# A change to a kernel

A Trainium2 kernel in Tile for eight cores. Each change is traced through the code before it is run; then its result is given, and at the end why.

## The kernel

This version passes the check below.

~~~python
import contextlib
import numpy as np
import ml_dtypes
import concourse.bass as bass
import concourse.tile as tile
from concourse import mybir
from concourse.libnrt import PhysicalAddress, get_dma_mask_from_physical, logical_to_physical_core_id
BF = mybir.dt.bfloat16
F32 = mybir.dt.float32
ACTF = mybir.ActivationFunctionType
OP = mybir.AluOpType
NB = ml_dtypes.bfloat16
C_ID, C_CEN, C_J = 0, 128, 256
KC = 258
C_HM, C_HM2, C_F9, C_E9, C_P0 = 0, 128, 272, 400, 528
KD = 784
CORES = ("core_a", "core_b", "hbm")
def input_shard_spec():
    return {"L0_attn_x": ("core_a", ("core_b", "hbm"), None),
            "L0_ffn_W1": (CORES, None, None), "L0_ffn_W2": (CORES, None, None), "L0_ffn_W3": (CORES, None, None)}
def _const_tables():
    t = np.zeros((128, KC), np.float32)
    u = np.zeros((128, KD), np.float32)
    p = np.arange(128)
    t[:, C_ID:C_ID + 128] = np.eye(128)
    t[:, C_CEN:C_CEN + 128] = np.eye(128) - 1.0 / 128
    t[:, C_J] = 1.0 / 128
    same = (p[:, None] // 8) == (p[None, :] // 8)
    u[:, C_HM:C_HM + 128] = same
    u[:, C_HM2:C_HM2 + 128] = same / 2048.0
    u[:, C_HM2 + 128:C_HM2 + 144] = (p[:, None] // 8 == np.arange(16)[None, :]) / 2048.0
    u[p, C_F9 + p % 8] = 1.0
    u[:, C_E9 + 8] = 1.0
    u[0, C_P0:C_P0 + 128] = 1.0
    u[1, C_P0 + 128:C_P0 + 256] = 1.0
    return t.astype(NB), u.astype(NB)
def _ptabs():
    t = np.zeros((8, 72, 144), np.float32)
    w = np.zeros((8, 3, 520), np.float32)
    for me in range(8):
        for r in range(8):
            if r // 4 != me // 4:
                continue
            for i in range(8):
                t[me, r * 9 + i, i:128:8] = 1.0
            t[me, r * 9 + 8, 128:144] = 1.0
        w[me, 0, :] = 1.0
        w[me, 1, 4] = 1.0 if me % 4 == 0 else 0.0
        w[me, 2, 515] = 1.0 if me % 4 == 3 else 0.0
    return t.astype(NB), w.astype(NB)
def _edge():
    t = np.zeros((8, 128, 5), np.float32)
    h = np.zeros((8, 64, 8), np.float32)
    for me in range(8):
        l, r = me % 4 == 0, me % 4 == 3
        t[me, :, 0] = 0.0 if l else 1.0
        t[me, :, 1] = 0.0 if r else 1.0
        t[me, :, 3:5] = 1e-5
        if l:
            t[me, 0:3, 3] = 1e35
        if r:
            t[me, 125:128, 4] = 1e35
        for i in range(4):
            if not l:
                h[me, (me - 1) * 8 + 4 + i, i] = 1.0
            if not r:
                h[me, (me + 1) * 8 + i, 4 + i] = 1.0
    return t, h.astype(NB)
def kernel(tc, ins, outs):
    nc = tc.nc
    A = lambda k: ins["L0_attn_" + k]
    x_in = A("x")[:, :, :].rearrange("b n c -> (b n) c")
    od = outs[0][:, :, :].rearrange("b n c -> (b n) c")
    c1, c2 = _const_tables()
    t72, tind = _ptabs()
    ctab = nc.inline_tensor(c1, name="ctab")
    dtab = nc.inline_tensor(c2, name="dtab")
    ptab = nc.inline_tensor(t72, name="ptab")
    itab = nc.inline_tensor(tind, name="itab")
    te, th8 = _edge()
    btab = nc.inline_tensor(te, name="btab")
    htab = nc.inline_tensor(th8, name="htab")
    wscr = nc.dram_tensor("wscr", [8, 512], BF)
    with contextlib.ExitStack() as ctx:
        sb = ctx.enter_context(tc.sbuf_pool(name="sb", bufs=1))
        wk = ctx.enter_context(tc.sbuf_pool(name="wk", bufs=10))
        psb = ctx.enter_context(tc.psum_pool(name="psb", bufs=2))
        pex = ctx.enter_context(tc.psum_pool(name="pex", bufs=2))
        pey = ctx.enter_context(tc.psum_pool(name="pey", bufs=2))
        pacc = ctx.enter_context(tc.psum_pool(name="pacc", bufs=1))
        T = lambda name, shape, dt=BF: sb.tile(shape, dt, name=name)
        V, S, P, G, Y = nc.vector, nc.scalar, nc.tensor, nc.gpsimd, nc.sync
        def ring(pool, tag):
            def alloc(dt=F32):
                n = 512 if dt == F32 else 1024
                return pool.tile([128, n], dt, name="ps_" + tag, tag=tag)
            return alloc
        PB, P1, P2 = ring(psb, "b"), ring(pex, "e"), ring(pey, "f")
        turn = [0]
        def PX(dt=F32):
            turn[0] += 1
            return (P1, P2)[turn[0] % 2](dt)
        wall = T("wall", [128, 8, 768])
        all72 = T("all72", [72, 128])
        every = T("every", [128, 7, 2, 256])
        allh = T("allh", [64, 128])
        ctx.enter_context(tc.manual_schedule())
        cc = ctx.enter_context(tc.collective(replica_groups=[list(range(8))], shared_outs=[wall[:], all72[:], every[:], allh[:]], sems=7))
        xa = T("xa", [128, 2, 2, 128])
        bnd = T("bnd", [8, 128])
        hpick = T("hpick", [64, 8])
        edge = T("edge", [128, 5], F32)
        pt72 = T("pt72", [72, 144])
        ind = T("ind", [128, 520])
        con = T("con", [128, KC])
        con2 = T("con2", [128, KD])
        wdB = T("wdB", [128, 128, 3])
        inw = T("inw", [128, 128])
        actw = T("actw", [128, 128])
        qkw = T("qkw", [128, 256])
        wg = T("wg", [128, 128])
        w1o = T("w1o", [128, 2, 128])
        w2o = T("w2o", [128, 2, 128])
        w3o = T("w3o", [128, 256])
        outw = T("outw", [128, 128])
        f1w = T("f1w", [128, 512])
        f2w = T("f2w", [128, 4, 128])
        fc1c = T("fc1c", [128, 4])
        f1bc = T("f1bc", [128, 4], F32)
        qk2 = T("qk2", [128, 256])
        fin2 = T("fin2", [128, 2, 128])
        finb = T("finb", [128, 2, 128], F32)
        ones = T("ones", [128, 264])
        hl = T("hl", [128, 128])
        wtok = T("wtok", [128, 4, 128])
        names = [("cpe1_w", 3), ("cpe1_b", 1), ("dwc_w", 3), ("dwc_b", 1), ("norm1_g", 1), ("norm1_b", 1), ("in_b", 1),
                 ("lepe_w", 3), ("cpe2_w", 3), ("actp_b", 1), ("lepe_b", 1), ("out_b", 1), ("cpe2_b", 1), ("norm2_g", 1), ("norm2_b", 1)]
        at, o = {}, 0
        for n, w in names:
            at[n] = (o, w)
            o += w
        prm = T("prm", [128, o])
        prf = T("prf", [128, o], F32)
        col16 = lambda n: prm[:, at[n][0]:at[n][0] + 1]
        col = lambda n: prf[:, at[n][0]:at[n][0] + 1]
        tap = lambda n, k: prf[:, at[n][0] + k:at[n][0] + k + 1]
        def lp(eng, n):
            o, w = at[n]
            src = A(n)[:, :, :].rearrange("c o k -> c (o k)") if w == 3 else A(n)[:].rearrange("(c o) -> c o", o=1)
            eng.dma_start(out=prm[:, o:o + w], in_=src)
        zz = T("zz", [128, 128])
        epsb = T("epsb", [128, 1], F32)
        warm = T("warm", [128, 1], F32)
        V.memset(zz[:], 0.0)
        V.memset(wg[:], 0.0)
        V.memset(epsb[:], 1e-5)
        Y.dma_start(out=xa[:], in_=x_in.rearrange("(c p j) d -> p c j d", c=2, j=2))
        S.dma_start(out=con[:], in_=ctab[:, :])
        S.dma_start(out=bnd[:], in_=x_in.rearrange("(h r) d -> h r d", r=4)[0:128:127])
        lp(S, "cpe1_w")
        S.activation(out=warm[:], in_=epsb[:], func=ACTF.Sqrt)
        G.dma_start(out=wg[0:8, :], in_=ins["L0_ffn_Wg"][:, :])
        lp(G, "cpe1_b")
        cc.remote_dma_broadcast_einops(allh[:], bnd[:], remote_sem=cc.sems[6], repeat="R p f -> S (R p) f")
        cc.wait_inc(cc.sems[6], 16, acquire=[allh[:]])
        pid = Y.partition_id()
        Y.dma_start(out=hpick[:], in_=htab[bass.ds(pid, 1), :, :].rearrange("o p k -> (o p) k"))
        for n in ("dwc_w", "norm1_b", "in_b"):
            lp(Y, n)
        V.memset(ind[:], 0.0)
        V.memset(qk2[:], 0.0)
        V.memset(qk2[0:2, :], 1.0)
        Y.dma_start(out=wdB[:].rearrange("p c k -> p (c k)"), in_=A("dwc_w")[:, :, :].rearrange("c o k -> (o) (c k)").broadcast_to([128, 384]))
        Y.dma_start(out=inw[:], in_=A("in_w")[:, :])
        Y.dma_start(out=w1o[:], in_=ins["L0_ffn_W1"][:, :, :].rearrange("o (p j) d -> p (o j) d", j=2))
        Y.dma_start(out=w2o[:], in_=ins["L0_ffn_W2"][:, :, :].rearrange("o (p j) d -> p (o j) d", j=2))
        Y.dma_start(out=w3o[:], in_=ins["L0_ffn_W3"][:, :, :].rearrange("o d h -> (o d) h"))
        Y.dma_start(out=edge[:], in_=btab[bass.ds(pid, 1), :, :].rearrange("o p k -> (o p) k"))
        Y.dma_start(out=ind[0:3, :], in_=itab[bass.ds(pid, 1), :, :].rearrange("o p k -> (o p) k"))
        Y.dma_start(out=qkw[:], in_=A("qk_w")[:, :])
        Y.dma_start(out=qk2[0:1, :], in_=A("qk_b")[None, :])
        Y.dma_start(out=con2[:], in_=dtab[:, :])
        Y.dma_start(out=actw[:], in_=A("actp_w")[:, :])
        Y.dma_start(out=pt72[:], in_=ptab[bass.ds(pid, 1), :, :].rearrange("o p k -> (o p) k"))
        lp(Y, "actp_b")
        lp(Y, "lepe_b")
        ident = con[:, C_ID:C_ID + 128]
        cen = con[:, C_CEN:C_CEN + 128]
        half = T("half", [128, 8], F32)
        m1 = T("m1", [128, 1], F32)
        mv = T("mv", [128, 5, 2], F32)
        V.memset(half[:], -0.5)
        V.memset(m1[:], -1.0)
        V.memset(mv[:, 4, :], 1.0)
        V.memset(ones[:], 1.0)
        V.memset(hl[:], 0.0)
        V.memset(wtok[:], 0.0)
        pfs = [pacc.tile([128, 512], F32, name=f"pf{c}") for c in range(2)]
        pfc = [p[:, 0:256] for p in pfs]
        def keep(k):
            for _ in range(k):
                P.matmul(pfc[0][:, 0:128], lhsT=zz[:], rhs=zz[:], start=True, stop=True, skip_group_check=True)
        def diag(D, base, n):
            for k in range(3):
                G.tensor_scalar(out=D[k][:], in0=base, scalar1=tap(n, k), scalar2=1.0, op0=OP.mult, op1=OP.mult)
        D1c, D1, DL, D2c, D2 = ([T(f"{n}{k}", [128, 128]) for k in range(3)] for n in ("D1c", "D1", "DL", "D2c", "D2"))
        keep(19)
        oB = at["lepe_w"][0]
        cx = at["cpe2_w"][0] + 1
        st = T("st", [128, 5, 6], F32)
        sd = T("sd", [128, 5], F32)
        rsb = T("rsb", [128, 5])
        rs0 = T("rs0", [128, 4], F32)
        xr = T("xr", [128, 520])
        xc = T("xc", [128, 520])
        wgT = T("wgT", [128, 8])
        stats = lambda cj: V.bn_stats(out=st[:, cj, :], in_=xa[:, cj // 2, cj % 2, :])
        aggr = lambda cj: V.bn_aggr(out=mv[:, cj, :], in_=st[:, cj, :])
        sqrt = lambda a, b: S.activation(out=sd[:, a:b], in_=mv[:, a:b, 1], func=ACTF.Sqrt, bias=epsb[:])
        def rstd(a, b):
            with nc.allow_low_precision("scale"):
                V.reciprocal(out=rsb[:, a:b], in_=sd[:, a:b])
        def spread0(p, o, cj, n):
            P.matmul(p[:, o:o + n], lhsT=rsb[:, cj:cj + 1].broadcast_to([128, 128]), rhs=ident[:, 0:n], start=True, stop=True, skip_group_check=True)
        stats(0)
        stats(1)
        V.tensor_copy(out=prf[:, 0:3:2], in_=prm[:, 0:3:2])
        V.tensor_scalar(out=prf[:, 1:2], in0=prm[:, 1:2], scalar1=1.0, scalar2=None, op0=OP.add)
        diag(D1c, cen, "cpe1_w")
        for n in ("norm1_g", "dwc_b", "out_b", "lepe_w", "cpe2_w", "cpe2_b", "norm2_g"):
            lp(G, n)
        stats(2)
        aggr(0)
        aggr(1)
        stats(3)
        aggr(2)
        aggr(3)
        for c in range(2):
            pxr = PX(BF)
            for j in range(2):
                P.transpose(pxr[:, j * 128:(j + 1) * 128], xa[:, c, j, :], ident)
            S.copy(out=xr[:, 256 * c:256 * c + 256], in_=pxr[:, 0:256])
        sqrt(0, 2)
        keep(3)
        pca, pcb = PB(), PB()
        P.matmul(pca[:, 0:256], lhsT=cen, rhs=xr[:, 0:256], start=True, stop=True)
        ph, pch = PX(), PX()
        P.matmul(ph[0:8, 0:128], lhsT=hpick[:], rhs=allh[:], start=True, stop=True)
        P.matmul(ph[:, 128:136], lhsT=allh[:], rhs=hpick[:], start=True, stop=True, skip_group_check=True)
        P.matmul(pcb[:, 0:256], lhsT=cen, rhs=xr[:, 256:512], start=True, stop=True)
        rstd(0, 2)
        V.bn_stats(out=st[0:8, 4, :], in_=ph[0:8, 0:128])
        S.copy(out=xc[:, 0:256], in_=pca[:, 0:256])
        sqrt(2, 4)
        S.copy(out=xr[:, 512:520], in_=ph[:, 128:136])
        rstd(2, 4)
        V.bn_aggr(out=mv[0:8, 4, :], in_=st[0:8, 4, :])
        keep(2)
        psa, psc = pfs[1], PB()
        spread0(psa, 0, 0, 128)
        spread0(psa, 128, 1, 128)
        P.matmul(pch[:, 0:8], lhsT=cen, rhs=xr[:, 512:520], start=True, stop=True)
        S.copy(out=xc[:, 256:512], in_=pcb[:, 0:256])
        sqrt(4, 5)
        S.copy(out=xc[:, 512:520], in_=pch[:, 0:8])
        pgt = PX(BF)
        P.transpose(pgt[:, 0:128], wg[:], ident)
        S.copy(out=wgT[:], in_=pgt[:, 0:8])
        keep(2)
        spread0(psc, 0, 2, 128)
        spread0(psc, 128, 3, 128)
        keep(1)
        pb = PX()
        P.matmul(pb[:, 8:16], lhsT=cen, rhs=wgT[:], start=True, stop=True)
        P.matmul(pb[:, 0:1], lhsT=cen, rhs=col16("cpe1_b"), start=True, stop=True)
        xn = T("xn", [128, 1032])
        xnv = [xn[:, 4 + 256 * c:260 + 256 * c].rearrange("q (p j) -> q j p", j=2) for c in range(2)]
        v3 = lambda a: a.rearrange("q (j p) -> q j p", j=2)
        V.tensor_tensor(out=xnv[0], in0=v3(xc[:, 0:256]), in1=v3(psa[:, 0:256]), op=OP.mult)
        rstd(4, 5)
        psh0 = pch[:, 8:16]
        P.matmul(psh0, lhsT=rsb[:, 4:5].broadcast_to([128, 128]), rhs=ident[:, 0:8], start=True, stop=True, skip_group_check=True)
        V.tensor_tensor(out=xnv[1], in0=v3(xc[:, 256:512]), in1=v3(psc[:, 0:256]), op=OP.mult)
        h4 = lambda a: a.rearrange("q (h k) -> q h k", h=2)
        V.tensor_tensor(out=xn[:].rearrange("q (h k) -> q h k", h=2)[:, :, 0:4], in0=h4(xc[:, 512:520]), in1=h4(psh0), op=OP.mult)
        for k in range(3):
            S.activation(out=D1[k][:], in_=ident, func=ACTF.Identity, scale=tap("cpe1_w", k))
        bb = T("bb", [128, 16], F32)
        wgc = T("wgc", [128, 16])
        V.tensor_copy(out=bb[:, 0:1], in_=pb[:, 0:1])
        V.tensor_copy(out=wgc[:, 0:8], in_=pb[:, 8:16])
        hf = T("hf", [128, 5], F32)
        V.tensor_scalar(out=hf[:], in0=prm[:, 4:9], scalar1=0.5, scalar2=None, op0=OP.mult)
        V.tensor_tensor(out=wgc[:, 8:16], in0=pb[:, 8:16], in1=wgc[:, 0:8], op=OP.subtract)
        V.reciprocal(out=rs0[:], in_=sd[:, 0:4])
        wsum = T("wsum", [128, 1], F32)
        V.reduce_sum(out=wsum[:], in_=hf[:, 0:3], axis=mybir.AxisListType.X)
        inwk = [T(f"inwk{k}", [128, 128]) for k in range(3)]
        wmine = T("wmine", [128, 768])
        pw12 = PX(BF)
        for j in range(2):
            P.transpose(pw12[:, j * 128:(j + 1) * 128], w1o[:, j, :], ident)
        for j in range(2):
            P.transpose(pw12[:, 256 + j * 128:384 + j * 128], w2o[:, j, :], ident)
        S.copy(out=wmine[:, 0:512], in_=pw12[:, 0:512])
        ch1 = [(1, 262), (263, 256)]
        ycs = T("ycs", [128, 520])
        sq = T("sq", [128, 520])
        py1 = []
        def conv1(ci):
            c0, n = ch1[ci]
            py = PB()
            py1.append(py)
            for k in range(3):
                P.matmul(py[:, 0:n], lhsT=D1c[k][:], rhs=xn[:, c0 - 1 + k:c0 - 1 + k + n], start=(k == 0), stop=(k == 2))
            S.activation(out=sq[:, c0:c0 + n], in_=py[:, 0:n], func=ACTF.Square, bias=bb[:, 0:1])
        conv1(0)
        pbi = PX()
        P.matmul(pbi[:, 0:1], lhsT=inw[:], rhs=col16("norm1_b"), start=True, stop=True)
        V.tensor_tensor(out=bb[:, 1:2], in0=pbi[:, 0:1], in1=col16("in_b"), op=OP.add)
        pw3 = PX(BF)
        w3v = w3o[:].rearrange("d (p j) -> d j p", j=2)
        for j in range(2):
            P.transpose(pw3[:, j * 128:(j + 1) * 128], w3v[:, j, :], ident)
        V.tensor_copy(out=wmine[:, 512:768], in_=pw3[:, 0:256])
        V.tensor_tensor(out=inwk[0][:], in0=inw[:], in1=wdB[:, :, 0], op=OP.mult)
        cc.remote_dma_broadcast_einops(wall[:], wmine[:], remote_sem=cc.sems[0], repeat="R p f -> S p R f")
        cc.wait_inc(cc.sems[0], 16, acquire=[wall[:]])
        conv1(1)
        pg = PX()
        for cj in range(4):
            P.matmul(pg[:, cj * 16:cj * 16 + 16], lhsT=xr[:, cj * 128:cj * 128 + 128], rhs=wgc[:], start=True, stop=True)
        lg2 = T("lg2", [128, 4, 16], F32)
        V.tensor_copy(out=lg2[:].rearrange("p a b -> p (a b)"), in_=pg[:, 0:64])
        lg = T("lg", [128, 4, 8], F32)
        srt = T("srt", [128, 4, 8], F32)
        s12 = T("s12", [128, 4], F32)
        dl = T("dl", [128, 4, 8], F32)
        msk = T("msk", [128, 4, 8], F32)
        th = T("th", [128, 4, 8], F32)
        G.tensor_scalar(out=hl[:, 0:1], in0=bb[:, 1:2], scalar1=wsum[:], scalar2=hf[:, 3:4], op0=OP.mult, op1=OP.add)
        G.tensor_scalar(out=hl[:, 1:3], in0=hf[:, 0:3:2], scalar1=bb[:, 1:2], scalar2=-1.0, op0=OP.mult, op1=OP.mult)
        for k in range(1, 3):
            G.tensor_tensor(out=inwk[k][:], in0=inw[:], in1=wdB[:, :, k], op=OP.mult)
        G.tensor_tensor(out=lg[:], in0=lg2[:, :, 0:8], in1=lg2[:, :, 8:16], op=OP.add)
        G.tensor_tensor(out=lg[:], in0=lg[:], in1=rs0[:].unsqueeze(2).broadcast_to([128, 4, 8]), op=OP.mult)
        G.tensor_copy(out=prf[:, oB:oB + 6], in_=prm[:, oB:oB + 6])
        G.tensor_copy(out=prf[:, 3:11], in_=prm[:, 3:11])
        diag(DL, ident, "lepe_w")
        G.tensor_scalar(out=prf[:, cx:cx + 1], in0=prf[:, cx:cx + 1], scalar1=1.0, scalar2=1.0, op0=OP.add, op1=OP.mult)
        xn1 = T("xn1", [128, 520])
        xi = T("xi", [128, 520])
        act = T("act", [128, 520])
        def var_cols(sqt, pc):
            pv = PX()
            for i, (c, a, b) in enumerate(pc):
                P.matmul(pv[:, i:i + 1], lhsT=sqt[:, c:c + 128], rhs=con[:, C_J:C_J + 1], start=True, stop=True)
            return pv
        def spread(rr, pc, alloc):
            pB = alloc()
            o = 0
            for i, (c, a, b) in enumerate(pc):
                P.matmul(pB[:, o:o + b - a], lhsT=rr[:, i:i + 1].broadcast_to([128, 128]), rhs=ident[:, a:b], start=True, stop=True)
                o += b - a
            return pB, o
        pcs = [[(1, 0, 128), (126, 3, 128), (135, 119, 128)], [(263, 0, 125), (388, 0, 3), (391, 0, 128)]]
        sds = [T(f"sd1{ci}", [128, 3], F32) for ci in range(2)]
        rrs = [T(f"rr1{ci}", [128, 3]) for ci in range(2)]
        def ln1_sd(ci):
            pv = var_cols(sq, pcs[ci])
            S.activation(out=sds[ci][:], in_=pv[:, 0:3], func=ACTF.Sqrt, bias=edge[:, 3 + ci:4 + ci])
        def ln1_y(ci):
            c0, n = ch1[ci]
            V.tensor_scalar(out=ycs[:, c0:c0 + n], in0=py1[ci][:, 0:n], scalar1=bb[:, 0:1], scalar2=hf[:, 4:5], op0=OP.add, op1=OP.mult)
        def ln1_rr(ci):
            with nc.allow_low_precision("scale"):
                V.reciprocal(out=rrs[ci][:], in_=sds[ci][:])
        pBs = []
        def ln1_mul(ci):
            c0, n = ch1[ci]
            V.tensor_tensor(out=xn1[:, c0:c0 + n], in0=ycs[:, c0:c0 + n], in1=pBs[ci][:, 0:n], op=OP.mult)
        ch3 = [(3, 258), (261, 256)]
        lep = T("lep", [128, 520])
        sho = T("sho", [128, 520])
        def conv(D, src, ci, p):
            c0, n = ch3[ci]
            for k in range(3):
                P.matmul(p[:, 0:n], lhsT=D[k][:], rhs=src[:, c0 - 1 + k:c0 - 1 + k + n], start=(k == 0), stop=(k == 2))
        def conv_out(p, dst, ci, bias):
            c0, n = ch3[ci]
            S.activation(out=dst[:, c0:c0 + n], in_=p[:, 0:n], func=ACTF.Identity, bias=bias)
        conv(D1, xn, 0, pfs[1])
        ln1_sd(0)
        ln1_y(0)
        keep(2)
        ln1_sd(1)
        ln1_rr(0)
        S.activation(out=warm[:], in_=epsb[:], func=ACTF.Tanh)
        keep(2)
        pBs.append(spread(rrs[0], pcs[0], PX)[0])
        pr6 = PX(BF)
        P.transpose(pr6[:, 0:128], hl[:], ident)
        psh = PB()
        conv(D1, xn, 1, psh)
        ln1_y(1)
        ln1_rr(1)
        xib = T("xib", [128, 128])
        V.tensor_copy(out=xib[:], in_=pr6[:, 0:128])
        ln1_mul(0)
        pBs.append(spread(rrs[1], pcs[1], PX)[0])
        xiv = xi[:, 4:516].rearrange("q (c p j) -> q c j p", c=2, j=2)
        kt = T("kt", [128, 4, 128])
        vt = T("vt", [128, 4, 128])
        chx = [(2, 260), (262, 256)]
        pxs = []
        thx = []
        def xi_mm(ci):
            c0, n = chx[ci]
            px = PX()
            P.matmul(px[:, 0:n], lhsT=xib[:], rhs=ind[:, c0:c0 + n], start=True, stop=False)
            for k in range(3):
                P.matmul(px[:, 0:n], lhsT=inwk[k][:], rhs=xn1[:, c0 - 1 + k:c0 - 1 + k + n], start=False, stop=(k == 2))
            pxs.append(px)
            t = wk.tile([128, 264], BF, name="thx")
            thx.append(t)
            S.activation(out=t[:, 0:n], in_=px[:, 0:n], func=ACTF.Tanh)
        def xi_mul(ci):
            c0, n = chx[ci]
            V.scalar_tensor_tensor(out=xi[:, c0:c0 + n], in0=thx[ci][:, 0:n], scalar=1.0, in1=pxs[ci][:, 0:n], op0=OP.add, op1=OP.mult)
            c = 2 if ci == 0 else 516
            G.tensor_scalar(out=xi[:, c:c + 2], in0=xi[:, c:c + 2], scalar1=edge[:, ci:ci + 1], scalar2=1.0, op0=OP.mult, op1=OP.mult)
        V.tensor_tensor(out=bb[:, 11:12], in0=col16("cpe1_b"), in1=col16("out_b"), op=OP.add)
        conv_out(psh, sho, 1, bb[:, 11:12])
        xi_mm(0)
        ln1_mul(1)
        for cj in range(4):
            V.max(out=srt[:, cj, :], in_=lg[:, cj, :])
        V.tensor_tensor(out=s12[:], in0=srt[:, :, 0], in1=srt[:, :, 1], op=OP.add)
        V.tensor_tensor(out=msk[:], in0=lg[:], in1=srt[:, :, 1:2].broadcast_to([128, 4, 8]), op=OP.is_ge)
        xi_mul(0)
        xi_mm(1)
        V.scalar_tensor_tensor(out=dl[:], in0=s12[:].unsqueeze(2).broadcast_to([128, 4, 8]), scalar=-0.5, in1=lg[:], op0=OP.mult, op1=OP.add)
        xi_mul(1)
        conv_out(pfs[1], sho, 0, bb[:, 11:12])
        S.activation(out=th[:], in_=dl[:], func=ACTF.Tanh)
        V.scalar_tensor_tensor(out=wtok[:, :, 0:8], in0=th[:], scalar=1.0, in1=msk[:], op0=OP.add, op1=OP.mult)
        diag(D2c, cen, "cpe2_w")
        diag(D2, ident, "cpe2_w")
        G.tensor_copy(out=prf[:, oB + 6:oB + 11], in_=prm[:, oB + 6:oB + 11])
        for c in (3, 516):
            G.tensor_scalar(out=sho[:, c:c + 1], in0=sho[:, c:c + 1], scalar1=edge[:, c // 516:c // 516 + 1], scalar2=1.0, op0=OP.mult, op1=OP.mult)
        pks = []
        ek = T("ek", [128, 512])
        ktf = kt[:].rearrange("p a b -> p (a b)")
        vtf = vt[:].rearrange("p a b -> p (a b)")
        def k_mm(c):
            pk = PX()
            for j in range(2):
                o = j * 128
                P.matmul(pk[:, o:o + 128], lhsT=xiv[:, c, j, :], rhs=qkw[:, 128:256], start=True, stop=False)
                P.matmul(pk[:, o:o + 128], lhsT=ones[:, 0:128], rhs=qk2[:, 128:256], start=False, stop=True)
            pks.append(pk)
            S.activation(out=ek[:, 256 * c:256 * c + 256], in_=pk[:, 0:256], func=ACTF.Exp, bias=m1[:])
        def k_out(c):
            V.scalar_tensor_tensor(out=ktf[:, 256 * c:256 * c + 256], in0=ek[:, 256 * c:256 * c + 256], scalar=1.0, in1=pks[c][:, 0:256], op0=OP.min, op1=OP.max)
        pvt = PB(BF)
        pw = PX(BF)
        wT = T("wT", [128, 512])
        wB = T("wB", [128, 8, 512])
        def v_tr(c):
            for j in range(2):
                P.transpose(pvt[:, (2 * c + j) * 128:(2 * c + j + 1) * 128], xiv[:, c, j, :], ident)
        q = T("q", [128, 520])
        def q_mm(ci, pq):
            c0, n = ch3[ci]
            P.matmul(pq[:, 0:n], lhsT=qkw[:, 0:128], rhs=xi[:, c0:c0 + n], start=True, stop=False)
            P.matmul(pq[:, 0:n], lhsT=qk2[:, 0:128], rhs=ones[:, 0:n], start=False, stop=True)
            eq = wk.tile([128, 264], BF, name="eq")
            S.activation(out=eq[:, 0:n], in_=pq[:, 0:n], func=ACTF.Exp, bias=m1[:])
            return lambda: V.scalar_tensor_tensor(out=q[:, c0:c0 + n], in0=eq[:, 0:n], scalar=1.0, in1=pq[:, 0:n], op0=OP.min, op1=OP.max)
        k_mm(0)
        q0 = q_mm(0, PB())
        k_mm(1)
        k_out(0)
        for c in range(2):
            v_tr(c)
        V.tensor_copy(out=vtf[:], in_=pvt[:, 0:512])
        k_out(1)
        for cj in range(4):
            P.transpose(pw[:, cj * 128:(cj + 1) * 128], wtok[:, cj, :], ident)
        S.mul(out=wT[:].rearrange("e (c p j) -> e c j p", c=2, j=2), in_=pw[:, 0:512].rearrange("e (c j p) -> e c j p", c=2, j=2), mul=0.25)
        for e in range(1, 8):
            Y.dma_start(out=wB[:, e, :], in_=wT[e:e + 1, :].unsqueeze(1).broadcast_to([1, 128, 512]))
        xo = xn[:, 4:516]
        xws = [T(f"xw{e}", [128, 512]) for e in range(8)]
        def xw_p(e):
            p = P2()
            P.matmul(p[:], lhsT=con2[:, C_P0 + 128 * e:C_P0 + 128 * e + 128], rhs=wT[:], start=True, stop=True)
            return lambda: V.tensor_tensor(out=xws[e][:], in0=xo, in1=p[:], op=OP.mult)
        ggs = {}
        s1s = {}
        def p1(i):
            e, j = i // 2, i % 2
            p = P1()
            P.matmul(p[:], lhsT=wall[:, e, j * 128:(j + 1) * 128], rhs=xo, start=True, stop=True)
            s1s[i] = wk.tile([128, 512], BF, name="s1")
            S.activation(out=s1s[i][:], in_=p[:], func=ACTF.Silu)
        q1 = q_mm(1, pfs[1])
        lp(Y, "norm2_b")
        Y.dma_start(out=outw[:], in_=A("out_w")[:, :])
        Y.dma_start(out=f1w[:], in_=A("fc1_w")[:, :])
        Y.dma_start(out=fc1c[:], in_=A("fc1_b")[:].rearrange("(k p) -> p k", p=128))
        Y.dma_start(out=f2w[:], in_=A("fc2_w")[:, :].rearrange("(k p) d -> p k d", p=128))
        Y.dma_start(out=fin2[:, 0, :], in_=A("cpe2_b")[None, :].broadcast_to([128, 128]))
        Y.dma_start(out=fin2[:, 1, :], in_=A("fc2_b")[None, :].broadcast_to([128, 128]))
        pkv = P1()
        pc9 = pfs[0][:, 256:384]
        for cj in range(4):
            P.matmul(pkv[:, 0:128], lhsT=vt[:, cj, :], rhs=kt[:, cj, :], start=(cj == 0), stop=(cj == 3))
        for cj in range(4):
            P.matmul(pc9, lhsT=con2[:, C_E9:C_E9 + 128], rhs=kt[:, cj, :], start=(cj == 0), stop=False, skip_group_check=True)
        xw0 = xw_p(0)
        q0()
        kvm = T("kvm", [128, 128])
        V.tensor_tensor(out=kvm[:], in0=pkv[:, 0:128], in1=con2[:, C_HM:C_HM + 128], op=OP.mult)
        q1()
        P.matmul(pc9, lhsT=con2[:, C_F9:C_F9 + 128], rhs=kvm[:], start=False, stop=True, skip_group_check=True)
        p1(0)
        mine9 = T("mine9", [9, 128])
        V.tensor_copy(out=mine9[:], in_=pfs[0][0:9, 256:384])
        cc.remote_dma_broadcast_einops(all72[:], mine9[:], remote_sem=cc.sems[1], repeat="R p f -> S (R p) f")
        cc.wait_inc(cc.sems[1], 16, acquire=[all72[:]])
        xw0()
        p1(1)
        pls = [PB(), PB()]
        conv(DL, xi, 0, pls[0])
        conv_out(pls[0], lep, 0, col("lepe_b"))
        def xw(e, eng):
            eng.tensor_tensor(out=xws[e][:], in0=xo, in1=wB[:, e, :], op=OP.mult)
        def p2(i, cs=(0, 1)):
            e, j = i // 2, i % 2
            a, b = 256 * cs[0], 256 * cs[-1] + 256
            p = P2()
            P.matmul(p[:, 0:b - a], lhsT=wall[:, e, 256 + j * 128:384 + j * 128], rhs=xws[e][:, a:b], start=True, stop=True)
            if i not in ggs:
                ggs[i] = wk.tile([128, 512], BF, name="gg")
            return lambda: V.tensor_tensor(out=ggs[i][:, a:b], in0=s1s[i][:, a:b], in1=p[:, 0:b - a], op=OP.mult)
        def pf_mm(i, cs=(0, 1)):
            e, j = i // 2, i % 2
            gv = ggs[i][:].rearrange("q (c p j) -> q c j p", c=2, j=2)
            for c, t in [(c, t) for c in cs for t in range(2)]:
                P.matmul(pfc[c][:, t * 128:t * 128 + 128], lhsT=gv[:, c, t, :], rhs=wall[:, e, 512 + j * 128:640 + j * 128],
                         start=(i == 0 and t == 0), stop=(i == 15), skip_group_check=True)
        ahead = [3]
        def step(i, more=1):
            p2(i)()
            if i > 1:
                pf_mm(i - 2)
            for _ in range(more):
                if ahead[0] < 16:
                    p1(ahead[0])
                    ahead[0] += 1
        kvb = T("kvb", [128, 144])
        a3 = T("a3", [128, 520])
        x2 = T("x2", [128, 520])
        qz = T("qz", [128, 520])
        xcs = T("xcs", [128, 512])
        sq2 = T("sq2", [128, 512])
        xn2 = T("xn2", [128, 512])
        hT = T("hT", [128, 2, 2, 2, 256])
        pcd = [[(3, 0), (131, 0), (133, 126)], [(261, 0), (389, 0)]]
        def act_mm(ci):
            c0, n = ch3[ci]
            pa = P1()
            P.matmul(pa[:, 0:n], lhsT=actw[:], rhs=xn1[:, c0:c0 + n], start=True, stop=True)
            S.activation(out=act[:, c0:c0 + n], in_=pa[:, 0:n], func=ACTF.Silu, bias=bb[:, 2:3], scale=2.0)
        rze = T("rze", [128, 5, 128])
        dn = T("dn", [128, 80], F32)
        rz = T("rz", [128, 80])
        def den_mm():
            pd = pfs[1][:, 400:480]
            for i, (c, a) in enumerate(pcd[0] + pcd[1]):
                P.matmul(pd[:, 16 * i:16 * i + 16], lhsT=q[:, c:c + 128], rhs=kvb[:, 128:144], start=True, stop=True, skip_group_check=True)
            V.tensor_scalar(out=dn[:], in0=pd, scalar1=1e-6, scalar2=None, op0=OP.add)
        def den_rec():
            with nc.allow_low_precision("scale"):
                V.reciprocal(out=rz[:], in_=dn[:])
        def den_out():
            V.tensor_copy(out=rze[:].rearrange("p m (h d) -> p (m h) d", d=8), in_=rz[:].unsqueeze(2).broadcast_to([128, 80, 8]))
        def scale_q(ci):
            c0, n = ch3[ci]
            pz = PB()
            o = 0
            for i, (c, a) in enumerate(pcd[ci]):
                P.matmul(pz[:, o:o + 128 - a], lhsT=rze[:, 3 * ci + i, :], rhs=ident[:, a:128], start=True, stop=True)
                o += 128 - a
            V.tensor_tensor(out=qz[:, c0:c0 + n], in0=q[:, c0:c0 + n], in1=pz[:, 0:n], op=OP.mult)
        def lepe_attn(ci):
            c0, n = ch3[ci]
            pl = PB()
            P.matmul(pl[:, 0:n], lhsT=ident, rhs=lep[:, c0:c0 + n], start=True, stop=False)
            P.matmul(pl[:, 0:n], lhsT=kvb[:, 0:128], rhs=qz[:, c0:c0 + n], start=False, stop=True)
            V.tensor_tensor(out=a3[:, c0:c0 + n], in0=act[:, c0:c0 + n], in1=pl[:, 0:n], op=OP.mult)
        def out_proj(ci):
            c0, n = ch3[ci]
            p = PB()
            P.matmul(p[:, 0:n], lhsT=outw[:], rhs=a3[:, c0:c0 + n], start=True, stop=True)
            V.tensor_tensor(out=x2[:, c0:c0 + n], in0=sho[:, c0:c0 + n], in1=p[:, 0:n], op=OP.add)
        def conv2():
            pys = [PB(), PB()]
            for c in range(2):
                for k in range(3):
                    P.matmul(pys[c][:, 0:256], lhsT=D2c[k][:], rhs=x2[:, 3 + 256 * c + k:3 + 256 * c + k + 256], start=(k == 0), stop=(k == 2))
            for func, dst in ((ACTF.Square, sq2), (ACTF.Identity, xcs)):
                for c in range(2):
                    S.activation(out=dst[:, 256 * c:256 * c + 256], in_=pys[c][:, 0:256], func=func, bias=bb[:, 3:4])
        rr2 = {}
        pc2 = [[(256 * c, 0, 128), (256 * c + 128, 0, 128)] for c in range(2)]
        def ln2a():
            pv = PB()
            for i in range(4):
                P.matmul(pv[:, i:i + 1], lhsT=sq2[:, 128 * i:128 * i + 128], rhs=con[:, C_J:C_J + 1], start=True, stop=True)
            for k in range(4):
                P.matmul(pv[:, 4 + k:5 + k], lhsT=f1w[:, k * 128:(k + 1) * 128], rhs=col16("norm2_b"), start=True, stop=True)
            vv = T("vv", [128, 4], F32)
            V.tensor_scalar(out=vv[:], in0=pv[:, 0:4], scalar1=1e-5, scalar2=None, op0=OP.add)
            V.tensor_tensor(out=f1bc[:], in0=pv[:, 4:8], in1=fc1c[:], op=OP.add)
            rr = T("rr2", [128, 4])
            G.tensor_tensor(out=rr[:], in0=vv[:], in1=half[:, 0:4], op=OP.pow)
            for c in range(2):
                rr2[c] = rr[:, 2 * c:2 * c + 2]
        def ln2b(c):
            pB, o = spread(rr2[c], pc2[c], PB)
            V.tensor_tensor(out=xn2[:, 256 * c:256 * c + 256], in0=xcs[:, 256 * c:256 * c + 256], in1=pB[:, 0:256], op=OP.mult)
        f1g = T("f1g", [128, 512])
        phs = {}
        psos = []
        def fc1(c, h, alloc):
            ph = alloc()
            phs[c, h] = ph
            for i in range(2):
                k = 2 * h + i
                P.matmul(ph[:, 256 * i:256 * i + 256], lhsT=f1g[:, k * 128:(k + 1) * 128], rhs=xn2[:, 256 * c:256 * c + 256], start=True, stop=True)
        def gelu(c, h):
            for i in range(2):
                k = 2 * h + i
                S.activation(out=hT[:, c, h, i, :], in_=phs[c, h][:, 256 * i:256 * i + 256], func=ACTF.Gelu, bias=f1bc[:, k:k + 1])
        tg = T("tg", [128, 512])
        so = T("so", [128, 512])
        ob = T("ob", [128, 512])
        def s_pre(c, alloc):
            psos.append(alloc())
            pso = psos[c]
            for j in range(2):
                o = pso[:, j * 128:(j + 1) * 128]
                for k in range(3):
                    b0 = 3 + 256 * c + k
                    P.matmul(o, lhsT=x2[:, b0:b0 + 256].rearrange("q (p j) -> q j p", j=2)[:, j, :], rhs=D2[k][:], start=(j == 0 and k == 0), stop=False, skip_group_check=True)
        def s_post(c, ks=range(4)):
            pso = psos[c]
            for k in ks:
                for j in range(2):
                    P.matmul(pso[:, j * 128:(j + 1) * 128], lhsT=hT[:, c, k // 2, k % 2, :].rearrange("q (p j) -> q j p", j=2)[:, j, :], rhs=f2w[:, k, :],
                             start=False, stop=(k == 3), skip_group_check=True)
        def s_out(c):
            V.tensor_tensor(out=so[:, 256 * c:256 * c + 256], in0=finb[:].rearrange("p j d -> p (j d)"), in1=psos[c][:, 0:256], op=OP.add)
        def own(c):
            Y.dma_start(out=od[256 * c:256 * c + 256, :].rearrange("(p j) d -> p j d", j=2),
                        in_=ob[:, 256 * c:256 * c + 256].rearrange("p (j d) -> p j d", j=2))
        def gather():
            for arm in tc.SwitchCoreId([mybir.EngineType.Pool, mybir.EngineType.SP], n=128):
                r = arm.logical % 8
                base = arm.logical - r
                phys = [logical_to_physical_core_id(base + i, arm.node_id_4) for i in range(8)]
                mask = [get_dma_mask_from_physical(phys[i], phys[0]) for i in range(8)]
                far = [m != mask[0] for m in mask]
                if r:
                    to = PhysicalAddress.from_phys(phys[0], node_id=arm.node_id_4)
                    for c in range(2):
                        cc.remote_dma(every[:, r - 1, c, :], ob[:, 256 * c:256 * c + 256], remote_sem=cc.sems[2 + 2 * c + far[r]],
                                      pid=to.pnc, routing_id=to.rid, dma_engine_mask=mask[r])
                else:
                    for c in range(2):
                        for f in range(2):
                            ranks = [i for i in range(1, 8) if far[i] == f]
                            runs = [(a, b) for a in ranks for b in ranks if b >= a and a - 1 not in ranks and b + 1 not in ranks
                                    and all(k in ranks for k in range(a, b))]
                            if not ranks:
                                continue
                            cc.wait_inc(cc.sems[2 + 2 * c + f], sum(bin(mask[i]).count("1") for i in ranks),
                                        acquire=[every[:, a - 1:b, c, :] for a, b in runs])
                            for a, b in runs:
                                Y.dma_start(out=od[512:4096, :].rearrange("(r c p j) d -> c p r (j d)", c=2, j=2, r=7)[c][:, a - 1:b, :],
                                            in_=every[:, a - 1:b, c, :])
        def fin(c):
            h = slice(256 * c, 256 * c + 256)
            tmp = wk.tile([128, 256], BF, name="tmp")
            us = wk.tile([128, 256], BF, name="us")
            S.activation(out=tg[:, h], in_=pfc[c], func=(ACTF.Tanh, ACTF.Silu)[c], scale=(1.0, 2.0)[c])
            last = lambda: V.tensor_tensor(out=ob[:, h], in0=tmp[:], in1=xa[:, c, :, :].rearrange("p j d -> p (j d)"), op=OP.add)
            if c == 0:
                return (lambda: V.tensor_tensor(out=us[:], in0=so[:, h], in1=pfc[c], op=OP.mult),
                        lambda: V.scalar_tensor_tensor(out=tmp[:], in0=tg[:, h], scalar=1.0, in1=us[:], op0=OP.add, op1=OP.mult), last)
            return (lambda: V.tensor_tensor(out=tmp[:], in0=tg[:, h], in1=so[:, h], op=OP.mult), last)
        xw(1, G)
        xw(2, G)
        xw(3, G)
        pb2 = pfs[0][:, 384:386]
        P.matmul(pb2[:, 0:1], lhsT=actw[:], rhs=col16("norm1_b"), start=True, stop=True)
        P.matmul(pb2[:, 1:2], lhsT=cen, rhs=col16("cpe2_b"), start=True, stop=True)
        V.tensor_tensor(out=bb[:, 2:3], in0=pb2[:, 0:1], in1=col("actp_b"), op=OP.add)
        V.tensor_copy(out=bb[:, 3:4], in_=pb2[:, 1:2])
        p2(0)()
        pe = pfs[1][:, 256:400]
        P.matmul(pe, lhsT=all72[:], rhs=pt72[:], start=True, stop=True, skip_group_check=True)
        V.tensor_tensor(out=kvb[:], in0=pe, in1=con2[:, C_HM2:C_HM2 + 144], op=OP.mult)
        p1(2)
        p2(1)()
        conv(DL, xi, 1, pls[1])
        conv_out(pls[1], lep, 1, col("lepe_b"))
        p1(3)
        den_mm()
        den_rec()
        den_out()
        p1(4)
        g2 = p2(2)
        pf_mm(0)
        act_mm(0)
        g2()
        pf_mm(1)
        act_mm(1)
        p2(3)()
        scale_q(0)
        scale_q(1)
        p1(5)
        p2(4)()
        pf_mm(2)
        p1(6)
        pf_mm(3)
        p1(7)
        p2(5)()
        for c in (3, 516):
            G.tensor_scalar(out=act[:, c:c + 1], in0=act[:, c:c + 1], scalar1=edge[:, c // 516:c // 516 + 1], scalar2=1.0, op0=OP.mult, op1=OP.mult)
        for e in range(4, 8):
            xw(e, G)
        G.tensor_scalar(out=f1g[:], in0=f1w[:], scalar1=col("norm2_g"), scalar2=1.0, op0=OP.mult, op1=OP.mult)
        for j in range(2):
            G.tensor_tensor(out=finb[:, j, :], in0=fin2[:, 0, :], in1=fin2[:, 1, :], op=OP.add)
        lepe_attn(0)
        lepe_attn(1)
        p1(8)
        p1(9)
        pf_mm(4)
        out_proj(0)
        g6 = p2(6)
        out_proj(1)
        g6()
        p1(10)
        ahead[0] = 11
        conv2()
        step(7)
        step(8)
        ln2a()
        step(9, 2)
        step(10)
        ln2b(0)
        ln2b(1)
        step(11)
        fc1(0, 0, PB)
        fc1(0, 1, PB)
        gelu(0, 0)
        gelu(0, 1)
        step(12)
        s_pre(0, P1)
        fc1(1, 0, P1)
        p2(13, (0,))()
        p2(14, (0,))()
        pf_mm(11)
        pf_mm(12)
        p2(15, (0,))()
        fc1(1, 1, PB)
        gelu(1, 0)
        gelu(1, 1)
        p2(13, (1,))()
        s_post(0, (0, 1))
        p2(14, (1,))()
        s_post(0, (2, 3))
        s_out(0)
        pf_mm(13, (0,))
        pf_mm(14, (0,))
        pf_mm(15, (0,))
        f0 = fin(0)
        p2(15, (1,))()
        f0[0]()
        f0[1]()
        f0[2]()
        own(0)
        s_pre(1, PB)
        s_post(1)
        pf_mm(13, (1,))
        s_out(1)
        pf_mm(14, (1,))
        pf_mm(15, (1,))
        for f in fin(1):
            f()
        own(1)
        gather()
~~~

## The check

Each version is built for the chip and then run in the instruction-level simulator with its race detector on. The run must end, and the outputs must be finite and agree with the reference within bounds. A version can fail by a data race, a semaphore race, a deadlock, NaN or inf, wrong values, a read of memory that it has not written, or a refusal by the build. The simulator fills memory that was never written with NaN and refuses most reads of bytes that still belong to an earlier tile. Tile gives a tile its slot at its first write; tiles of one tag take their slots in the order in which the code first writes them, while other ready work may be reordered; a deadlock over slots is found when the kernel is built. The race detector takes semaphore waits and drains, with what follows from them, as order. Queue order serves between TensorE's matmuls and transposes, except in the row-tile case below; on another engine it does not order a compute instruction's write after an earlier compute instruction's read, whatever the distance. It also counts as data races, when nothing orders them, two engines on one PSUM bank and 32-partition quadrant, reads included; two matmuls from different row tiles of one tiling mode into one bank and quadrant; and two Pool instructions in which different Q7 cores both read or both write the same 16 partitions, the cores being counted from each operand's start partition. A wait on an engine's compute instruction covers its earlier compute instructions. Most reads of SBUF or PSUM bytes last written under another tensor's name are refused, padding included.

## Change 1, to the kernel above

~~~diff
--- before.py
+++ after.py
@@ -49,8 +49,7 @@
         w[me, 2, 515] = 1.0 if me % 4 == 3 else 0.0
     return t.astype(NB), w.astype(NB)
 def _edge():
-    t = np.zeros((8, 128, 5), np.float32)
-    h = np.zeros((8, 64, 8), np.float32)
+    t = np.zeros((8, 128, 21), np.float32)
     for me in range(8):
         l, r = me % 4 == 0, me % 4 == 3
         t[me, :, 0] = 0.0 if l else 1.0
@@ -62,10 +61,10 @@
             t[me, 125:128, 4] = 1e35
         for i in range(4):
             if not l:
-                h[me, (me - 1) * 8 + 4 + i, i] = 1.0
+                t[me, 16 + (me - 1) * 2 + i // 2, 5 + 8 * (i % 2) + i] = 1.0
             if not r:
-                h[me, (me + 1) * 8 + i, 4 + i] = 1.0
-    return t, h.astype(NB)
+                t[me, (me + 1) * 2 + i // 2, 5 + 8 * (i % 2) + 4 + i] = 1.0
+    return t
 def kernel(tc, ins, outs):
     nc = tc.nc
     A = lambda k: ins["L0_attn_" + k]
@@ -77,9 +76,8 @@
     dtab = nc.inline_tensor(c2, name="dtab")
     ptab = nc.inline_tensor(t72, name="ptab")
     itab = nc.inline_tensor(tind, name="itab")
-    te, th8 = _edge()
+    te = _edge()
     btab = nc.inline_tensor(te, name="btab")
-    htab = nc.inline_tensor(th8, name="htab")
     wscr = nc.dram_tensor("wscr", [8, 512], BF)
     with contextlib.ExitStack() as ctx:
         sb = ctx.enter_context(tc.sbuf_pool(name="sb", bufs=1))
@@ -103,13 +101,12 @@
         wall = T("wall", [128, 8, 768])
         all72 = T("all72", [72, 128])
         every = T("every", [128, 7, 2, 256])
-        allh = T("allh", [64, 128])
+        allh = T("allh", [32, 256])
         ctx.enter_context(tc.manual_schedule())
         cc = ctx.enter_context(tc.collective(replica_groups=[list(range(8))], shared_outs=[wall[:], all72[:], every[:], allh[:]], sems=7))
         xa = T("xa", [128, 2, 2, 128])
-        bnd = T("bnd", [8, 128])
-        hpick = T("hpick", [64, 8])
-        edge = T("edge", [128, 5], F32)
+        hpick = T("hpick", [32, 16])
+        edge = T("edge", [128, 21], F32)
         pt72 = T("pt72", [72, 144])
         ind = T("ind", [128, 520])
         con = T("con", [128, KC])
@@ -156,29 +153,33 @@
         V.memset(epsb[:], 1e-5)
         Y.dma_start(out=xa[:], in_=x_in.rearrange("(c p j) d -> p c j d", c=2, j=2))
         S.dma_start(out=con[:], in_=ctab[:, :])
-        S.dma_start(out=bnd[:], in_=x_in.rearrange("(h r) d -> h r d", r=4)[0:128:127])
-        lp(S, "cpe1_w")
         S.activation(out=warm[:], in_=epsb[:], func=ACTF.Sqrt)
+        lp(Y, "cpe1_w")
         G.dma_start(out=wg[0:8, :], in_=ins["L0_ffn_Wg"][:, :])
         lp(G, "cpe1_b")
-        cc.remote_dma_broadcast_einops(allh[:], bnd[:], remote_sem=cc.sems[6], repeat="R p f -> S (R p) f")
-        cc.wait_inc(cc.sems[6], 16, acquire=[allh[:]])
+        for r0, p0, c in ((0, 0, 0), (16, 126, 1)):
+            cc.remote_dma_broadcast_einops(allh[r0:r0 + 16, :], xa[p0:p0 + 2, c].rearrange("p j d -> p (j d)"), remote_sem=cc.sems[6], repeat="R p f -> S (R p) f")
+        cc.wait_inc(cc.sems[6], 32, acquire=[allh[:]])
+        lp(G, "norm1_g")
         pid = Y.partition_id()
-        Y.dma_start(out=hpick[:], in_=htab[bass.ds(pid, 1), :, :].rearrange("o p k -> (o p) k"))
-        for n in ("dwc_w", "norm1_b", "in_b"):
-            lp(Y, n)
+        Y.dma_start(out=edge[:], in_=btab[bass.ds(pid, 1), :, :].rearrange("o p k -> (o p) k"))
+        Y.dma_start(out=w1o[:], in_=ins["L0_ffn_W1"][:, :, :].rearrange("o (p j) d -> p (o j) d", j=2))
+        Y.dma_start(out=w2o[:], in_=ins["L0_ffn_W2"][:, :, :].rearrange("o (p j) d -> p (o j) d", j=2))
+        Y.dma_start(out=w3o[:], in_=ins["L0_ffn_W3"][:, :, :].rearrange("o d h -> (o d) h"))
+        lp(Y, "dwc_b")
+        lp(Y, "dwc_w")
         V.memset(ind[:], 0.0)
         V.memset(qk2[:], 0.0)
         V.memset(qk2[0:2, :], 1.0)
+        Y.dma_start(out=inw[:], in_=A("in_w")[:, :])
         Y.dma_start(out=wdB[:].rearrange("p c k -> p (c k)"), in_=A("dwc_w")[:, :, :].rearrange("c o k -> (o) (c k)").broadcast_to([128, 384]))
-        Y.dma_start(out=inw[:], in_=A("in_w")[:, :])
-        Y.dma_start(out=w1o[:], in_=ins["L0_ffn_W1"][:, :, :].rearrange("o (p j) d -> p (o j) d", j=2))
-        Y.dma_start(out=w2o[:], in_=ins["L0_ffn_W2"][:, :, :].rearrange("o (p j) d -> p (o j) d", j=2))
-        Y.dma_start(out=w3o[:], in_=ins["L0_ffn_W3"][:, :, :].rearrange("o d h -> (o d) h"))
-        Y.dma_start(out=edge[:], in_=btab[bass.ds(pid, 1), :, :].rearrange("o p k -> (o p) k"))
+        lp(Y, "norm1_b")
+        lp(Y, "in_b")
         Y.dma_start(out=ind[0:3, :], in_=itab[bass.ds(pid, 1), :, :].rearrange("o p k -> (o p) k"))
         Y.dma_start(out=qkw[:], in_=A("qk_w")[:, :])
         Y.dma_start(out=qk2[0:1, :], in_=A("qk_b")[None, :])
+        lp(Y, "out_b")
+        lp(Y, "lepe_w")
         Y.dma_start(out=con2[:], in_=dtab[:, :])
         Y.dma_start(out=actw[:], in_=A("actp_w")[:, :])
         Y.dma_start(out=pt72[:], in_=ptab[bass.ds(pid, 1), :, :].rearrange("o p k -> (o p) k"))
@@ -204,7 +205,7 @@
             for k in range(3):
                 G.tensor_scalar(out=D[k][:], in0=base, scalar1=tap(n, k), scalar2=1.0, op0=OP.mult, op1=OP.mult)
         D1c, D1, DL, D2c, D2 = ([T(f"{n}{k}", [128, 128]) for k in range(3)] for n in ("D1c", "D1", "DL", "D2c", "D2"))
-        keep(19)
+        keep(24)
         oB = at["lepe_w"][0]
         cx = at["cpe2_w"][0] + 1
         st = T("st", [128, 5, 6], F32)
@@ -224,77 +225,73 @@
             P.matmul(p[:, o:o + n], lhsT=rsb[:, cj:cj + 1].broadcast_to([128, 128]), rhs=ident[:, 0:n], start=True, stop=True, skip_group_check=True)
         stats(0)
         stats(1)
-        V.tensor_copy(out=prf[:, 0:3:2], in_=prm[:, 0:3:2])
-        V.tensor_scalar(out=prf[:, 1:2], in0=prm[:, 1:2], scalar1=1.0, scalar2=None, op0=OP.add)
-        diag(D1c, cen, "cpe1_w")
-        for n in ("norm1_g", "dwc_b", "out_b", "lepe_w", "cpe2_w", "cpe2_b", "norm2_g"):
-            lp(G, n)
-        stats(2)
         aggr(0)
         aggr(1)
+        stats(2)
+        rstd(0, 2)
         stats(3)
         aggr(2)
         aggr(3)
+        V.tensor_copy(out=prf[:, 0:3:2], in_=prm[:, 0:3:2])
+        V.tensor_scalar(out=prf[:, 1:2], in0=prm[:, 1:2], scalar1=1.0, scalar2=None, op0=OP.add)
+        rstd(2, 4)
+        G.tensor_copy(out=hpick[:], in_=edge[0:32, 5:21])
+        diag(D1c, cen, "cpe1_w")
         for c in range(2):
             pxr = PX(BF)
             for j in range(2):
                 P.transpose(pxr[:, j * 128:(j + 1) * 128], xa[:, c, j, :], ident)
             S.copy(out=xr[:, 256 * c:256 * c + 256], in_=pxr[:, 0:256])
-        sqrt(0, 2)
-        keep(3)
+            if c == 0:
+                sqrt(0, 2)
+        sqrt(2, 4)
+        keep(2)
         pca, pcb = PB(), PB()
         P.matmul(pca[:, 0:256], lhsT=cen, rhs=xr[:, 0:256], start=True, stop=True)
-        ph, pch = PX(), PX()
-        P.matmul(ph[0:8, 0:128], lhsT=hpick[:], rhs=allh[:], start=True, stop=True)
-        P.matmul(ph[:, 128:136], lhsT=allh[:], rhs=hpick[:], start=True, stop=True, skip_group_check=True)
-        P.matmul(pcb[:, 0:256], lhsT=cen, rhs=xr[:, 256:512], start=True, stop=True)
-        rstd(0, 2)
-        V.bn_stats(out=st[0:8, 4, :], in_=ph[0:8, 0:128])
-        S.copy(out=xc[:, 0:256], in_=pca[:, 0:256])
-        sqrt(2, 4)
-        S.copy(out=xr[:, 512:520], in_=ph[:, 128:136])
-        rstd(2, 4)
-        V.bn_aggr(out=mv[0:8, 4, :], in_=st[0:8, 4, :])
-        keep(2)
         psa, psc = pfs[1], PB()
         spread0(psa, 0, 0, 128)
         spread0(psa, 128, 1, 128)
+        P.matmul(pcb[:, 0:256], lhsT=cen, rhs=xr[:, 256:512], start=True, stop=True)
+        S.copy(out=xc[:, 0:256], in_=pca[:, 0:256])
+        S.copy(out=xc[:, 256:512], in_=pcb[:, 0:256])
+        ph, pch = PX(), PX()
+        for j in range(2):
+            P.matmul(ph[0:8, 0:128], lhsT=hpick[:, 8 * j:8 * j + 8], rhs=allh[:, 128 * j:128 * j + 128], start=(j == 0), stop=(j == 1))
+        for j in range(2):
+            P.matmul(ph[:, 128:136], lhsT=allh[:, 128 * j:128 * j + 128], rhs=hpick[:, 8 * j:8 * j + 8], start=(j == 0), stop=(j == 1), skip_group_check=True)
+        S.copy(out=xr[:, 512:520], in_=ph[:, 128:136])
+        spread0(psc, 0, 2, 128)
+        spread0(psc, 128, 3, 128)
         P.matmul(pch[:, 0:8], lhsT=cen, rhs=xr[:, 512:520], start=True, stop=True)
-        S.copy(out=xc[:, 256:512], in_=pcb[:, 0:256])
-        sqrt(4, 5)
         S.copy(out=xc[:, 512:520], in_=pch[:, 0:8])
         pgt = PX(BF)
         P.transpose(pgt[:, 0:128], wg[:], ident)
         S.copy(out=wgT[:], in_=pgt[:, 0:8])
-        keep(2)
-        spread0(psc, 0, 2, 128)
-        spread0(psc, 128, 3, 128)
-        keep(1)
-        pb = PX()
-        P.matmul(pb[:, 8:16], lhsT=cen, rhs=wgT[:], start=True, stop=True)
-        P.matmul(pb[:, 0:1], lhsT=cen, rhs=col16("cpe1_b"), start=True, stop=True)
         xn = T("xn", [128, 1032])
         xnv = [xn[:, 4 + 256 * c:260 + 256 * c].rearrange("q (p j) -> q j p", j=2) for c in range(2)]
         v3 = lambda a: a.rearrange("q (j p) -> q j p", j=2)
         V.tensor_tensor(out=xnv[0], in0=v3(xc[:, 0:256]), in1=v3(psa[:, 0:256]), op=OP.mult)
+        V.bn_stats(out=st[0:8, 4, :], in_=ph[0:8, 0:128])
+        V.bn_aggr(out=mv[0:8, 4, :], in_=st[0:8, 4, :])
+        sqrt(4, 5)
         rstd(4, 5)
+        V.tensor_tensor(out=xnv[1], in0=v3(xc[:, 256:512]), in1=v3(psc[:, 0:256]), op=OP.mult)
         psh0 = pch[:, 8:16]
         P.matmul(psh0, lhsT=rsb[:, 4:5].broadcast_to([128, 128]), rhs=ident[:, 0:8], start=True, stop=True, skip_group_check=True)
-        V.tensor_tensor(out=xnv[1], in0=v3(xc[:, 256:512]), in1=v3(psc[:, 0:256]), op=OP.mult)
+        keep(2)
+        pb = PX()
+        P.matmul(pb[:, 8:16], lhsT=cen, rhs=wgT[:], start=True, stop=True)
+        P.matmul(pb[:, 0:1], lhsT=cen, rhs=col16("cpe1_b"), start=True, stop=True)
         h4 = lambda a: a.rearrange("q (h k) -> q h k", h=2)
         V.tensor_tensor(out=xn[:].rearrange("q (h k) -> q h k", h=2)[:, :, 0:4], in0=h4(xc[:, 512:520]), in1=h4(psh0), op=OP.mult)
-        for k in range(3):
-            S.activation(out=D1[k][:], in_=ident, func=ACTF.Identity, scale=tap("cpe1_w", k))
         bb = T("bb", [128, 16], F32)
         wgc = T("wgc", [128, 16])
         V.tensor_copy(out=bb[:, 0:1], in_=pb[:, 0:1])
         V.tensor_copy(out=wgc[:, 0:8], in_=pb[:, 8:16])
+        for k in range(3):
+            V.tensor_scalar(out=D1[k][:], in0=ident, scalar1=tap("cpe1_w", k), scalar2=None, op0=OP.mult)
         hf = T("hf", [128, 5], F32)
-        V.tensor_scalar(out=hf[:], in0=prm[:, 4:9], scalar1=0.5, scalar2=None, op0=OP.mult)
         V.tensor_tensor(out=wgc[:, 8:16], in0=pb[:, 8:16], in1=wgc[:, 0:8], op=OP.subtract)
-        V.reciprocal(out=rs0[:], in_=sd[:, 0:4])
-        wsum = T("wsum", [128, 1], F32)
-        V.reduce_sum(out=wsum[:], in_=hf[:, 0:3], axis=mybir.AxisListType.X)
         inwk = [T(f"inwk{k}", [128, 128]) for k in range(3)]
         wmine = T("wmine", [128, 768])
         pw12 = PX(BF)
@@ -317,15 +314,20 @@
         conv1(0)
         pbi = PX()
         P.matmul(pbi[:, 0:1], lhsT=inw[:], rhs=col16("norm1_b"), start=True, stop=True)
-        V.tensor_tensor(out=bb[:, 1:2], in0=pbi[:, 0:1], in1=col16("in_b"), op=OP.add)
         pw3 = PX(BF)
         w3v = w3o[:].rearrange("d (p j) -> d j p", j=2)
         for j in range(2):
             P.transpose(pw3[:, j * 128:(j + 1) * 128], w3v[:, j, :], ident)
         V.tensor_copy(out=wmine[:, 512:768], in_=pw3[:, 0:256])
+        V.tensor_scalar(out=hf[:], in0=prm[:, 4:9], scalar1=0.5, scalar2=None, op0=OP.mult)
+        wsum = T("wsum", [128, 1], F32)
+        V.reduce_sum(out=wsum[:], in_=hf[:, 0:3], axis=mybir.AxisListType.X)
+        V.reciprocal(out=rs0[:], in_=sd[:, 0:4])
+        V.tensor_tensor(out=bb[:, 1:2], in0=pbi[:, 0:1], in1=col16("in_b"), op=OP.add)
         V.tensor_tensor(out=inwk[0][:], in0=inw[:], in1=wdB[:, :, 0], op=OP.mult)
         cc.remote_dma_broadcast_einops(wall[:], wmine[:], remote_sem=cc.sems[0], repeat="R p f -> S p R f")
         cc.wait_inc(cc.sems[0], 16, acquire=[wall[:]])
+        lp(G, "cpe2_w")
         conv1(1)
         pg = PX()
         for cj in range(4):
@@ -344,6 +346,8 @@
             G.tensor_tensor(out=inwk[k][:], in0=inw[:], in1=wdB[:, :, k], op=OP.mult)
         G.tensor_tensor(out=lg[:], in0=lg2[:, :, 0:8], in1=lg2[:, :, 8:16], op=OP.add)
         G.tensor_tensor(out=lg[:], in0=lg[:], in1=rs0[:].unsqueeze(2).broadcast_to([128, 4, 8]), op=OP.mult)
+        for n in ("cpe2_b", "norm2_g"):
+            lp(G, n)
         G.tensor_copy(out=prf[:, oB:oB + 6], in_=prm[:, oB:oB + 6])
         G.tensor_copy(out=prf[:, 3:11], in_=prm[:, 3:11])
         diag(DL, ident, "lepe_w")
~~~

### Trace

1. The hunks in diff order:
   - `_edge`: `btab` widens from 5 to 21 float32 columns, and `th8` and `htab` go.
   - Tiles: `allh` becomes [32, 256], `hpick` [32, 16], `edge` [128, 21]; `bnd` is removed.
   - Load section: `bnd`'s load goes. Two broadcasts from `xa` replace one, with a wait of 32 on `cc.sems[6]`. The parameter loads are reordered over the Y and G queues.
   - `keep(19)` becomes `keep(24)`, writing only `pfs[0]`.
   - Statistics section: `rstd(0, 2)`, `rstd(2, 4)` and the three `sqrt` calls move, `hpick` is made by a Pool copy, and the halo matmuls become pairs. PSUM rings "b", "e" and "f" are touched.
   - `D1` is built on Vector instead of Scalar.
   - `hf`, `wsum`, `rs0` and `bb[:, 1:2]` move below `conv1(0)`.
   - The `cpe2_w`, `cpe2_b` and `norm2_g` loads move later on G.

2. Halo table. Does the new row and column indexing match the new layout? `xa` is loaded with "(c p j) d", so `xa[0:2, 0]` holds tokens 0..3 and `xa[126:128, 1]` holds 256+252 = 508 up to 511. The first broadcast fills `allh` rows 2R+p, the second rows 16+2R+p, with j choosing the column half. For me=1, i=3, left: row 16+0+1 = 17, column 5+8+3 = 16, hence `hpick[17, 11]`, which is j=1, k=3. That is token 508+2+1 = 511 of rank 0, as before. For me=1, i=0, right: row 4, column 9, hence `hpick[4, 4]`, token 0 of rank 2. For me=6, i=3, right: row 7*2+1 = 15, column 5+8+7 = 20, the last column. The mapping is right.

3. Semaphore 6. One 16-count broadcast served a wait of 16. Now two broadcasts of the same kind feed one wait of 32 that acquires all of `allh`. The two destinations are rows 0..15 and 16..31, with no overlap and no gap. No intermediate value is waited for, so the total closes this.

4. `hpick`. The writer is `G.tensor_copy(out=hpick[:], in_=edge[0:32, 5:21])`, with both operands in SBUF and starting at partition 0. `edge` is written earlier by Y's DMA. Ones and zeros are exact in bf16. The matmuls with `lhsT=hpick[:, 8*j:8*j+8]` come later in the code. Shapes are [32, 8] against [32, 128], giving [8, 128]; the reverse gives [128, 8]. Both are legal.

5. Parameter loads. Which column is written before which read? `hf` reads `prm[:, 4:9]`: `dwc_w` at 4..6, `dwc_b` at 7, `norm1_g` at 8, all loaded above it. `prf[:, oB:oB+6]` reads `lepe_w` and `cpe2_w`, the latter loaded by `lp(G, "cpe2_w")` after the `wall` wait and before that copy. `prf[:, 3:11]` reads through `in_b` at column 10. `out_b` is loaded on Y before `bb[:, 11:12]`. All are written first.

6. Statistics section, Vector order as written: `stats(0)`, `stats(1)`, `aggr(0)`, `aggr(1)`, `stats(2)`, `rstd(0, 2)`, `stats(3)`, `aggr(2)`, `aggr(3)`, the two `prf` writes, `rstd(2, 4)`. What does `rstd` read? Its body is `V.reciprocal(out=rsb[:, a:b], in_=sd[:, a:b])`. Who writes `sd`? Only `sqrt`, through `S.activation(out=sd[:, a:b], in_=mv[:, a:b, 1], func=ACTF.Sqrt, bias=epsb[:])`.

7. Where are the `sqrt` calls now? `sqrt(0, 2)` stands inside the `for c in range(2)` loop, under `if c == 0`, and `sqrt(2, 4)` after the loop. Both follow `rstd(0, 2)` and `rstd(2, 4)` in the code. In the version before the change, `sqrt(0, 2)` came before `rstd(0, 2)`, and `sqrt(2, 4)` before `rstd(2, 4)`.

8. Could something else fill `sd` first? `sd = T("sd", [128, 5], F32)` is only an allocation. The memsets cover `zz`, `wg`, `epsb`, `ind`, `qk2`, `half`, `m1`, `mv[:, 4, :]`, `ones`, `hl` and `wtok`; `sd` is not among them. No DMA targets it. The helpers `sqrt` and `rstd` build their instruction when called, so position in the code is position in the trace.

9. Could dependency tracking turn the pair round? Dependencies come from the access history in the order traced. A read that precedes the write yields a write-after-read edge from `rstd` to `sqrt`, and no read-after-write edge. Moving the write ahead of the read would break that edge. So `rstd(0, 2)` reads `sd[:, 0:2]` with no prior write, on every core and every schedule. `sd` also has no slot from a first write at that point.

10. The consequence if the read were let through: `rsb[:, 0:2]` would be the reciprocal of NaN fill, and `spread0(psa, 0, 0, 128)` would carry it into `xn`. The read of unwritten memory comes before any such NaN shows.

11. Remaining places, PSUM rings. `turn` gives pxr0 "f", pxr1 "e", `ph` "f", `pch` "e", `pgt` "f" into pxr0's slot, `pb` "e" into pxr1's slot. Both earlier tiles are read by Scalar copies traced above. `psc` takes `pca`'s slot in ring "b" after `S.copy(out=xc[:, 0:256], ...)`. No cycle follows from this.

12. Halo accumulation in `ph`: the pair into `ph[0:8, 0:128]` ends with `stop` before the pair into `ph[:, 128:136]` starts. The second start clears bits in a shared bank, but as the Trainium skill's PSUM page states, `first_mm` clears bits and not data. The first group is finished, so its values stay.

13. `D1` on Vector: `in0=ident`, a [P,1] float32 scalar from `prf` and an SBUF output, all legal. `prf[:, 0:3]` is written above. `sqrt(4, 5)` still precedes `rstd(4, 5)`, after `bn_aggr`. `rs0` reads `sd[:, 0:4]` below the `sqrt` calls. These hold.

14. Weighing: the halo rework, counts and loads close. One fault is certain and independent of schedule: `rstd(0, 2)` reads `sd` before `sqrt(0, 2)` has written it, and `rstd(2, 4)` repeats it for columns 2 and 3. The expected first report is a read of never-written memory, with NaN as the alternative name if the read itself is tolerated, and a build refusal less likely.

Verdict before the run: it reads memory that it has not written, or goes out of bounds (chance of passing: 3 in 100).

### Result

The version read memory that it had not written, or went out of bounds.

~~~text
concourse.bass_interp.WorkerFailure: Worker process crashed during simulation: 3 (exit code 1), 4 (exit code 1), 6 (exit code 1), 7 (exit code 1), 8 (exit code 1)
Worker 3 raised RuntimeError: Attempt to read data for sbuf tensor sd_241 (id: 60) accessed memory that's uninitialized
(The other workers' errors are in this exception's `raised`, and on stderr.)
~~~

## Trying a fix

Steps 6 to 9 of the trace hold the fault. Worker 3's `sd_241` is the tile `sd`, which `rstd(0, 2)` reads before `sqrt(0, 2)` is traced; `rstd(2, 4)` repeats the slip. Tracing each `sqrt` first, by moving the transpose loop and `sqrt(2, 4)` up, cures both and keeps every engine's queue order.

~~~diff
--- before.py
+++ after.py
@@ -229,13 +229,4 @@
         aggr(1)
         stats(2)
-        rstd(0, 2)
-        stats(3)
-        aggr(2)
-        aggr(3)
-        V.tensor_copy(out=prf[:, 0:3:2], in_=prm[:, 0:3:2])
-        V.tensor_scalar(out=prf[:, 1:2], in0=prm[:, 1:2], scalar1=1.0, scalar2=None, op0=OP.add)
-        rstd(2, 4)
-        G.tensor_copy(out=hpick[:], in_=edge[0:32, 5:21])
-        diag(D1c, cen, "cpe1_w")
         for c in range(2):
             pxr = PX(BF)
@@ -245,5 +236,14 @@
             if c == 0:
                 sqrt(0, 2)
+        rstd(0, 2)
+        stats(3)
+        aggr(2)
+        aggr(3)
         sqrt(2, 4)
+        V.tensor_copy(out=prf[:, 0:3:2], in_=prm[:, 0:3:2])
+        V.tensor_scalar(out=prf[:, 1:2], in0=prm[:, 1:2], scalar1=1.0, scalar2=None, op0=OP.add)
+        rstd(2, 4)
+        G.tensor_copy(out=hpick[:], in_=edge[0:32, 5:21])
+        diag(D1c, cen, "cpe1_w")
         keep(2)
         pca, pcb = PB(), PB()
~~~

Both reciprocals now follow the square roots that fill their columns, so `sd` is written before each read. Tile names, ring turns and each engine's own order stay as the change has them, and no wait cycle appears: `sqrt(0, 2)` needs only `aggr(0)` and `aggr(1)`. The remaining risk is a fault hidden behind the early stop, chiefly in the paired broadcasts with their count of 32 or in the halo matmuls. Chance of passing: 85 in 100.

The patched version passed the check.

The run confirms that tracing each `sqrt` before its `rstd` cures the fault, and that the rest of change 1 passes the check (the patched version was not run on a chip). Each engine's own order stays, and nothing of the change is given up. No run tested either hunk alone. The forecast says that "`sqrt(0, 2)` needs only `aggr(0)` and `aggr(1)`"; it also reads `epsb` through `bias=epsb[:]`, filled by `V.memset(epsb[:], 1e-5)`.

## Why change 1 failed

The deciding rule, refusal of unwritten reads, comes from the check; that a read traced before its writer gets no dependency on it comes from how Tile tracks accesses. In the passing kernel `sqrt(0, 2)` and `sqrt(2, 4)` stood before their `rstd` calls. On a chip (not run) `rsb[:, 0:4]` would hold reciprocals of leftover bytes, which reach `xn` through `psa` and `psc`.

The trace in hindsight. The forecast was right, and by the real cause; steps 6 to 9 decided it. One detail of step 1 is false: `bb[:, 1:2]` already stood below `conv1(0)` before the change and only moves further down. Nothing in the forecast rests on it.

The result settles the doubt left in step 14: the build did not refuse the kernel, and the read itself was reported before any NaN. Step 9's account of the edge agrees with the message, and with the pass once the order in the code was turned round.

That pass supports the closings of steps 2 to 5 and 11 to 13 in the simulator. The lines that they treat stay as change 1 has them, except that the transpose loop of step 11 and the calls `sqrt(0, 2)` and `sqrt(2, 4)` stand further up, with the ring turns unchanged.

To carry over. When a change reorders calls to small helpers such as `sqrt` and `rstd`, list, for each read that moved or whose writer moved, the traced line that first writes those columns; under Tile a read traced before its writer gets no dependency on it.
